# A change to a kernel

A Trainium2 kernel in Tile for eight cores. Each change is traced through the code before it is run; then its result is given, and at the end why.

## The inputs

From the reference program:

~~~python
kernel_name = 'mk_recurrent_d1_jaxref_r8_1856e0'
~~~

The reference program's inputs, by name, type and shape, before any split over the cores:

~~~text
L0_attn_x: bfloat16 [2, 1024, 512]
L0_attn_w_qkv: bfloat16 [1536, 512]
L0_attn_b_qkv: bfloat16 [1536]
L0_attn_w_out: bfloat16 [512, 512]
L0_attn_b_out: bfloat16 [512]
L0_ffn_w_gate: bfloat16 [8, 170, 64]
L0_ffn_w_up: bfloat16 [8, 170, 64]
L0_ffn_w_down: bfloat16 [8, 64, 170]
~~~

## The kernel

This version passes the check below.

~~~python
import numpy as np
import ml_dtypes
import concourse.bass as bass
import concourse.tile as tile
from concourse import replica_groups as rg
from concourse import mybir
from concourse.masks import make_identity
BF = mybir.dt.bfloat16
F32 = mybir.dt.float32
AF = mybir.ActivationFunctionType
ALU = mybir.AluOpType
AX = mybir.AxisListType
def input_shard_spec():
    return {"L0_attn_x": ("core_a", None, None)}
def _oct_struct():
    triples = [(1, 2, 3), (1, 4, 5), (1, 7, 6), (2, 4, 6), (2, 5, 7), (3, 4, 7), (3, 6, 5)]
    s = np.zeros((8, 8, 8), np.int64)
    s[0, 0, 0] = 1
    for i in range(1, 8):
        s[0, i, i] = 1
        s[i, 0, i] = 1
        s[i, i, 0] = -1
    for a, b, c in triples:
        for x, y, z in ((a, b, c), (b, c, a), (c, a, b)):
            s[x, y, z] = 1
            s[y, x, z] = -1
    return s
OCT = _oct_struct()
def _sign(i, k):
    return int(OCT[i ^ k, i, k])
def _tables():
    bf = ml_dtypes.bfloat16
    pos = np.arange(1024, dtype=np.float64)
    kal = np.zeros((4, 5, 4, 2, 1024), np.float32)
    qal = np.zeros((4, 5, 4, 2, 1024), np.float32)
    for r in range(4):
        for g in range(2):
            for j in range(4):
                v = (2.0 ** (-(8 * r + 2 * j + g + 1) / 4.0)) * pos
                a1 = v.astype(bf).astype(np.float64)
                a2 = (v - a1).astype(bf).astype(np.float64)
                a3 = (v - a1 - a2).astype(bf).astype(np.float64)
                kal[r, 0, j, g] = 1.0
                kal[r, 1, j, g] = a1
                kal[r, 2, j, g] = a2
                kal[r, 3, j, g] = a3
                kal[r, 4, j, g] = 1.0
                qal[r, 1:4, j, g] = 1.0
                qal[r, 4, j, g] = -v
    signs = np.zeros((128, 4), np.float32)
    for v, (s0, s1) in enumerate(((1, 1), (1, -1), (-1, 1), (-1, -1))):
        signs[:64, v] = s0
        signs[64:, v] = s1
    mk = np.zeros((128, 640), np.float32)
    for p in range(128):
        mk[p, 385 + p : 512] = -1e30
        mk[p, 512 : 512 + p] = -1e30
    return kal.astype(bf), qal.astype(bf), signs, mk.astype(bf)
VAR = {(1, 1): 0, (1, -1): 1, (-1, 1): 2, (-1, -1): 3}
def kernel(tc, ins, outs):
    nc = tc.nc
    x = ins["L0_attn_x"]
    wqkv = ins["L0_attn_w_qkv"]
    bqkv = ins["L0_attn_b_qkv"]
    wout = ins["L0_attn_w_out"]
    bout = ins["L0_attn_b_out"]
    wg, wu, wd = ins["L0_ffn_w_gate"], ins["L0_ffn_w_up"], ins["L0_ffn_w_down"]
    out = outs[0]
    kal_np, qal_np, signs_np, mk_np = _tables()
    t_kal = nc.inline_tensor(kal_np, name="t_kal")
    t_qal = nc.inline_tensor(qal_np, name="t_qal")
    t_signs = nc.inline_tensor(signs_np, name="t_signs")
    t_mk = nc.inline_tensor(mk_np, name="t_mk")
    groups = [list(range(8))]
    with (
        tc.sbuf_pool(name="const", bufs=1) as cp,
        tc.sbuf_pool(name="work", bufs=2) as wp,
        tc.sbuf_pool(name="pexp", bufs=12) as pp,
        tc.psum_pool(name="ps_s", bufs=5) as ps_s,
        tc.psum_pool(name="ps_o", bufs=1) as ps_o,
        tc.psum_pool(name="ps_m", bufs=2) as ps_m,
    ):
        pid = nc.sync.partition_id()
        r4 = pid % 4
        xt = cp.tile([128, 8, 512], BF, name="xt")
        xv = x[0].rearrange("(t p) d -> p t d", p=128)
        nc.sync.dma_start(out=xt[:, 0:2], in_=xv[:, 0:2])
        nc.scalar.dma_start(out=xt[:, 2:4], in_=xv[:, 2:4])
        nc.sync.dma_start(out=xt[:, 4:6], in_=xv[:, 4:6])
        nc.scalar.dma_start(out=xt[:, 6:8], in_=xv[:, 6:8])
        wq3 = cp.tile([128, 3, 512], BF, name="wq3")
        nc.sync.dma_start(
            out=wq3[:], in_=wqkv.rearrange("(k r) c -> r k c", k=3)[bass.ds(r4 * 128, 128)]
        )
        b3 = cp.tile([128, 3, 1], BF, name="b3")
        nc.sync.dma_start(
            out=b3[:], in_=bqkv.rearrange("(k r o) -> r k o", k=3, o=1)[bass.ds(r4 * 128, 128)]
        )
        mk = cp.tile([128, 640], BF, name="mk")
        nc.sync.dma_start(out=mk[:], in_=t_mk[:])
        ident = cp.tile([128, 128], BF, name="ident")
        eps = cp.tile([128, 1], F32, name="eps")
        nc.gpsimd.memset(eps[:], 1e-5)
        mhalf = cp.tile([128, 4], F32, name="mhalf")
        nc.gpsimd.memset(mhalf[:], -0.5)
        warm = cp.tile([128, 1], F32, name="warm")
        nc.scalar.activation(warm[:], eps[:], AF.Exp)
        make_identity(nc, ident[:])
        kaug = cp.tile([128, 2, 1024], BF, name="kaug")
        nc.gpsimd.memset(kaug[:].rearrange("p g q -> p (g q)").bitcast(F32), 0.0)
        qp = cp.tile([128, 2, 4, 1024], BF, name="qp")
        zeros = cp.tile([128, 512], BF, name="zeros")
        nc.vector.memset(zeros[:].bitcast(F32), 0.0)
        nc.vector.memset(qp[:, 0].rearrange("p j q -> p (j q)").bitcast(F32), 0.0)
        nc.gpsimd.memset(qp[:, 1].rearrange("p j q -> p (j q)").bitcast(F32), 0.0)
        wgu = cp.tile([85, 2, 2, 8, 64], BF, name="wgu")
        for m, w in enumerate((wg, wu)):
            for h in range(2):
                nc.sync.dma_start(out=wgu[:, m, h], in_=w.rearrange("j (h p) d -> h p j d", h=2)[h])
        wdn = cp.tile([128, 4, 170], BF, name="wdn")
        nc.sync.dma_start(out=wdn[:], in_=wd.rearrange("(t j) d o -> (j d) t o", j=2))
        nc.sync.dma_start(
            out=kaug[0:20], in_=t_kal[bass.ds(r4, 1)].rearrange("o r j g q -> (o r j) g q")
        )
        for j in range(4):
            nc.sync.dma_start(
                out=qp[j : 17 + j : 4, :, j],
                in_=t_qal[bass.ds(r4, 1)].rearrange("o r j g q -> (o r) j g q")[:, j],
            )
        signs = cp.tile([128, 4], F32, name="signs")
        nc.sync.dma_start(out=signs[:], in_=t_signs[:])
        ones_f = cp.tile([128, 128], F32, name="ones_f")
        nc.gpsimd.memset(ones_f[:], 1.0)
        ones_r = cp.tile([128, 128], BF, name="ones_r")
        nc.gpsimd.memset(ones_r[:], 0.0)
        nc.gpsimd.memset(ones_r[0:1, :], 1.0)
        mt = cp.tile([128, 8, 2, 128], BF, name="mt")
        vv = cp.tile([128, 8, 8, 18], BF, name="vv")
        nc.gpsimd.memset(vv[:, :, :, 16:18], 1.0)
        bias = cp.tile([128, 4], F32, name="bias")
        def st_tile(shape, dt):
            return ps_s.tile(shape, dt, name="st", tag="s")
        def s_tile(shape, dt):
            return ps_s.tile(shape, dt, name="s", tag="s")
        def m_tile(shape, dt):
            return ps_m.tile(shape, dt, name="m", tag="m")
        rr = [0]
        def h_tile(shape, dt):
            rr[0] ^= 1
            return (s_tile if rr[0] else st_tile)(shape, dt)
        mv = cp.tile([128, 8, 2], F32, name="mv")
        rstd = cp.tile([128, 8], F32, name="rstd")
        nmr = cp.tile([128, 8], F32, name="nmr")
        xn = cp.tile([128, 8, 512], BF, name="xn")
        xnT = cp.tile([128, 4, 1024], BF, name="xnT")
        xoT = cp.tile([128, 4, 4, 256], BF, name="xoT")
        def ln_stats(ts):
            for t in ts:
                st6 = wp.tile([128, 6], F32, name="st6", tag="st6", bufs=4)
                nc.vector.bn_stats(out=st6[:], in_=xt[:, t])
                nc.vector.bn_aggr(out=mv[:, t], in_=st6[:])
        def ln_rstd(a, b):
            ve = wp.tile([128, b - a], F32, name="ve", tag="ve")
            nc.vector.tensor_scalar(ve[:], mv[:, a:b, 1], 1e-5, None, op0=ALU.add)
            nc.gpsimd.tensor_tensor(rstd[:, a:b], ve[:], mhalf[:, 0 : b - a], op=ALU.pow)
        def ln_norm(a, b):
            nc.vector.scalar_tensor_tensor(
                out=nmr[:, a:b], in0=mv[:, a:b, 0], scalar=-1.0, in1=rstd[:, a:b], op0=ALU.mult, op1=ALU.mult
            )
            for t in range(a, b):
                nc.vector.tensor_scalar(
                    xn[:, t], xt[:, t], rstd[:, t : t + 1], nmr[:, t : t + 1], op0=ALU.mult, op1=ALU.add
                )
        busy = ps_o.tile([128, 512], F32, name="busy", tag="ops")
        def keep_warm(n):
            for _ in range(n):
                nc.tensor.matmul(busy[:], zeros[:, 0:128], zeros[:], start=True, stop=True)
        def xT(t):
            if t == 6:
                ps = ps_o.tile([128, 2, 4, 128], BF, name="busy2", tag="ops")
            else:
                ps = s_tile([128, 2, 4, 128], BF)
            for u in range(2):
                for c in range(4):
                    nc.tensor.transpose(ps[:, u, c], xn[:, t + u, 128 * c : 128 * c + 128], ident[:])
            return ps
        wqkT = cp.tile([128, 2, 4, 128], BF, name="wqkT")
        wvT = cp.tile([128, 4, 128], BF, name="wvT")
        perm = ident[:].rearrange("p (j g d) -> p g d j", j=4, g=2)
        permc = cp.tile([128, 128], BF, name="permc")
        def weight_turns():
            for kind in (0, 1):
                ps = h_tile([128, 4, 128], F32)
                for c in range(4):
                    nc.tensor.matmul(
                        ps[:, c].rearrange("p (g d j) -> p g d j", g=2, j=4), wq3[:, kind, 128 * c : 128 * c + 128], perm,
                        start=True, stop=True,
                    )
                nc.scalar.copy(wqkT[:, kind], ps[:])
        def bias_turn():
            ps = h_tile([128, 2], F32)
            nc.tensor.matmul(ps[:], permc[:], b3[:, 0:2].rearrange("p k o -> p (k o)"), start=True, stop=True)
            nc.scalar.copy(bias[:, 0:2], ps[:])
            nc.scalar.mul(bias[:, 3:4], ps[:, 0:1], 0.25)
            nc.gpsimd.tensor_copy(bias[:, 2:3], b3[:, 2])
        def value_turn():
            ps = h_tile([128, 4, 128], BF)
            for c in range(4):
                nc.tensor.transpose(ps[:, c], wq3[:, 2, 128 * c : 128 * c + 128], ident[:])
            nc.scalar.copy(wvT[:], ps[:])
        qd = [cp.tile([128, 1024], BF, name=f"qd{g}") for g in range(2)]
        def o_tile(shape, dt):
            return ps_o.tile(shape, dt, name="early", tag="ops")
        def proj_k(hf):
            cs = slice(512 * hf, 512 * hf + 512)
            ps = (m_tile if hf else h_tile)([128, 512], F32)
            for c in range(4):
                nc.tensor.matmul(ps[:], wqkT[:, 1, c], xnT[:, c, cs], start=(c == 0), stop=(c == 3))
            for g in range(2):
                gs = slice(64 * g, 64 * g + 64)
                if g == 0 or hf == 1:
                    nc.scalar.activation(kaug[64:128, g, cs], ps[gs], AF.Identity, bias=bias[gs, 1:2])
                else:
                    nc.vector.tensor_scalar(kaug[64:128, g, cs], ps[gs], bias[gs, 1:2], None, op0=ALU.add)
        def proj_q(hf):
            cs = slice(512 * hf, 512 * hf + 512)
            ps = (o_tile if hf else h_tile)([128, 512], F32)
            for c in range(4):
                nc.tensor.matmul(ps[:], wqkT[:, 0, c], xnT[:, c, cs], start=(c == 0), stop=(c == 3))
            for g in range(2):
                gs = slice(64 * g, 64 * g + 64)
                if g == 0 or hf == 1:
                    nc.scalar.activation(qd[g][64:128, cs], ps[gs], AF.Identity, bias=bias[gs, 3:4], scale=0.25)
                else:
                    nc.vector.tensor_scalar(
                        qd[g][64:128, cs], ps[gs], bias[gs, 0:1], 0.25, op0=ALU.add, op1=ALU.mult
                    )
            if hf == 0:
                spread_q(0)
        def spread_q(hf):
            cs = slice(512 * hf, 512 * hf + 512)
            for g in range(2):
                for j in range(4):
                    eng = (nc.sync, nc.gpsimd)[j % 2]
                    eng.dma_start(out=qp[64 + j : 128 : 4, g, j, cs], in_=qd[g][64 + j : 128 : 4, cs])
        def proj_v(hf):
            ps = (o_tile if hf else h_tile)([128, 4, 128], F32)
            for u in range(4):
                t = 4 * hf + u
                for c in range(4):
                    nc.tensor.matmul(
                        ps[:, u], xnT[:, c, 128 * t : 128 * t + 128], wvT[:, c], start=(c == 0), stop=(c == 3)
                    )
            nc.scalar.copy(
                vv[:, 4 * hf : 4 * hf + 4, :, 0:16], ps[:].rearrange("p u (h d) -> p u h d", h=8)
            )
        def turn(t, eng):
            ps = xT(t)
            eng(xnT[:, :, 128 * t : 128 * t + 256].rearrange("p c (u q) -> p u c q", u=2), ps[:])
        def own_dma(hf):
            if hf == 0:
                nc.sync.dma_start(out=xoT[:, :, 0, 0:128], in_=xnT[:, :, bass.ds(r4 * 128, 128)])
                return
            for i in range(2):
                nc.sync.dma_start(
                    out=xoT[:, :, 0, 128 + 64 * i : 192 + 64 * i], in_=xnT[:, :, bass.ds(768 - 256 * i + r4 * 64, 64)]
                )
        sums = cp.tile([128, 3], F32, name="sums")
        nc.gpsimd.memset(sums[:], 0.0)
        junk = cp.tile([128, 1024], BF, name="junk")
        mean = cp.tile([128, 3], F32, name="mean")
        thr = cp.tile([128, 3], F32, name="thr")
        inv = cp.tile([128, 3], F32, name="inv")
        off = cp.tile([128, 1], F32, name="off")
        nc.gpsimd.memset(off[:], -192.0)
        shift = cp.tile([128, 1], F32, name="shift")
        nc.gpsimd.memset(shift[:], 192.0)
        prod = cp.tile([128, 2], F32, name="prod")
        zhalf = prod[:, 1:2]
        tgu = cp.tile([85, 2, 2, 512], BF, name="tgu")
        wgu_f = wgu[:].rearrange("p m h j d -> p m h (j d)")
        tdn = cp.tile([128, 4, 192], BF, name="tdn")
        nc.gpsimd.memset(tdn[:, :, 170:192], 192.0)
        tT = cp.tile([128, 4, 2, 2, 170], BF, name="tT")
        aM = cp.tile([128, 4, 512], BF, name="aM")
        aR = cp.tile([128, 4, 512], BF, name="aR")
        woT = cp.tile([128, 4, 512], BF, name="woT")
        def absum(m):
            if m < 2:
                nc.scalar.activation(
                    junk[0:85], wgu[:, m].rearrange("p h j d -> p (h j d)"), AF.Abs, accum_out=sums[0:85, m : m + 1]
                )
                return
            nc.scalar.activation(
                junk[:, 0:680], wdn[:].rearrange("p t o -> p (t o)"), AF.Abs, accum_out=sums[:, 2:3]
            )
        def scales():
            ps = m_tile([128, 3], F32)
            nc.tensor.matmul(ps[:], ones_f[:], sums[:], start=True, stop=True)
            nc.vector.tensor_scalar(mean[:], ps[:], 1.0 / 87040.0, None, op0=ALU.mult)
            nc.vector.tensor_scalar(thr[:], mean[:], 0.5, None, op0=ALU.mult)
            nc.vector.reciprocal(inv[:], mean[:])
            nc.vector.tensor_mul(prod[:, 0:1], mean[:, 0:1], mean[:, 1:2])
            nc.vector.scalar_tensor_tensor(
                out=prod[:, 1:2], in0=prod[:, 0:1], scalar=0.25, in1=mean[:, 2:3], op0=ALU.mult, op1=ALU.mult
            )
        def variants(tt):
            ts = slice(128 * tt, 128 * tt + 128)
            for v in range(1, 4):
                nc.gpsimd.tensor_scalar(
                    xoT[:, :, v, ts], xoT[:, :, 0, ts], signs[:, v : v + 1], 1.0, op0=ALU.mult, op1=ALU.mult
                )
        def prep_gu(m):
            ps = m_tile([128, 4, 2, 86], BF)
            for jp in range(4):
                for h in range(2):
                    nc.tensor.transpose(
                        ps[:, jp, h, 0:85], tgu[:, m, h, 128 * jp : 128 * jp + 128], ident[0:85, 0:85]
                    )
            nc.scalar.activation(
                tT[:, :, 0, m].rearrange("p j (h o) -> p j h o", h=2), ps[:, :, :, 0:85], AF.Identity, bias=off[:]
            )
            nc.sync.dma_start(out=tT[0:64, :, 1, m], in_=tT[64:128, :, 0, m])
            nc.sync.dma_start(out=tT[64:128, :, 1, m], in_=tT[0:64, :, 0, m])
        def prep_wo(c2):
            ps = m_tile([128, 2, 4, 128], BF)
            for u in range(2):
                c = 2 * c2 + u
                for t in range(4):
                    nc.tensor.transpose(ps[:, u, t], wo[:, t, 128 * c : 128 * c + 128], ident[:])
            nc.scalar.copy(woT[:, 2 * c2 : 2 * c2 + 2], ps[:].rearrange("p u t c -> p u (t c)"))
        def prep_dn():
            ps = m_tile([128, 4, 128], BF)
            pr = m_tile([128, 4, 2, 64], F32)
            for t in range(4):
                nc.tensor.transpose(ps[:, t], tdn[:, t, 0:128], ident[:])
            for t in range(4):
                for b in range(2):
                    for u in range(2):
                        jj = b ^ u
                        nc.tensor.matmul(
                            pr[64 * b : 64 * b + 64, t, u], tdn[:, t, 128:192], ident[:, 64 * jj : 64 * jj + 64],
                            start=True, stop=True, skip_group_check=True,
                        )
            psf = ps[:].rearrange("p t c -> p (t c)")
            nc.scalar.activation(aM[:, 0], psf, AF.Identity, bias=off[:])
            nc.scalar.activation(aR[:, 0], pr[:].rearrange("p t u d -> p (t u d)"), AF.Identity, bias=off[:])
            nc.gpsimd.tensor_scalar(aM[:, 1], aM[:, 0], -1.0, 1.0, op0=ALU.mult, op1=ALU.mult)
            nc.gpsimd.tensor_copy(aM[:, 2:4], aM[:, 0:2])
            for v in range(1, 4):
                nc.gpsimd.tensor_scalar(aR[:, v], aR[:, 0], signs[:, v : v + 1], 1.0, op0=ALU.mult, op1=ALU.mult)
        engs = {mybir.EngineType.PE, mybir.EngineType.Activation, mybir.EngineType.DVE}
        manual = tc.manual_schedule(engines=engs)
        manual.__enter__()
        tb4 = nc.tensor.partition_id() // 4 * 4
        nc.gpsimd.tensor_copy(permc[:].rearrange("p (g d j) -> p g d j", g=2, j=4), perm)
        ln_stats([0, 1])
        ln_rstd(0, 2)
        ln_stats([2, 3])
        ln_rstd(2, 4)
        nc.gpsimd.memset(mt[:].rearrange("p t g c -> p (t g c)").bitcast(F32), 0.0)
        ln_norm(0, 2)
        ln_norm(2, 4)
        ln_stats([4])
        keep_warm(14)
        weight_turns()
        turn(0, nc.scalar.copy)
        turn(2, nc.vector.tensor_copy)
        bias_turn()
        ln_stats([5])
        value_turn()
        absum(0)
        keep_warm(3)
        ln_stats([6])
        wo = cp.tile([128, 4, 512], BF, name="wo")
        nc.sync.dma_start(out=wo[:], in_=wout.rearrange("(t p) c -> p t c", p=128))
        xo = cp.tile([128, 2, 512], BF, name="xo")
        nc.sync.dma_start(out=xo[:, 0], in_=x[0, bass.ds(r4 * 128, 128), :])
        for i in range(2):
            nc.sync.dma_start(out=xo[64 * i : 64 * i + 64, 1], in_=x[0, bass.ds(768 - 256 * i + r4 * 64, 64), :])
        bo = cp.tile([128, 512], BF, name="bo")
        nc.gpsimd.memset(bo[:].bitcast(F32), 0.0)
        nc.sync.dma_start(out=bo[0:1, :], in_=bout.rearrange("(o c) -> o c", o=1))
        proj_q(0)
        proj_k(0)
        ln_stats([7])
        ln_rstd(4, 8)
        own_dma(0)
        variants(0)
        proj_v(0)
        absum(2)
        prep_wo(0)
        keep_warm(2)
        absum(1)
        gout = cp.tile([128, 2, 512], F32, name="gout")
        hbs = [cp.tile([128, 8, 128], BF, name=f"hb{t}") for t in range(2)]
        hrs = [cp.tile([128, 4, 2, 64], BF, name=f"hr{t}") for t in range(2)]
        hTs = [cp.tile([128, 12, 128], BF, name=f"hT{t}") for t in range(2)]
        for t in range(2):
            nc.gpsimd.memset(hrs[t][:, :, :, 42:64], 0.0)
        def hparts(tt, k):
            return (hbs[tt][:, k], slice(0, 128)), (hrs[tt][:, k // 2, k % 2, 0:42], slice(128, 170))
        def gate(tt, k):
            ps = m_tile([128, 2, 170], F32)
            for c in range(4):
                J = (2 * c) ^ k
                v = VAR[(_sign(2 * c, k), _sign(2 * c + 1, k))]
                nc.tensor.matmul(
                    ps[:], xoT[:, c, v, 128 * tt : 128 * tt + 128], tT[:, J // 2, J % 2],
                    start=(c == 0), stop=(c == 3),
                )
            th = wp.tile([128, 170], F32, name="th", tag="th", bufs=4)
            nc.scalar.activation(th[:], ps[:, 0], AF.Tanh, scale=thr[:, 0:1])
            if tt == 1 and k >= 7:
                pr = wp.tile([128, 170], F32, name="pr", tag="pr")
                nc.vector.scalar_tensor_tensor(
                    out=pr[:], in0=th[:], scalar=1.0, in1=ps[:, 0], op0=ALU.add, op1=ALU.mult
                )
                for dst, cs in hparts(tt, k):
                    nc.vector.tensor_mul(dst, pr[:, cs], ps[:, 1, cs])
                return
            gu = wp.tile([128, 2, 170], F32, name="gu", tag="gu", bufs=4)
            nc.scalar.copy(gu[:], ps[:])
            pr = wp.tile([128, 170], F32, name="pr", tag="pr")
            nc.gpsimd.tensor_mul(pr[:], gu[:, 0], gu[:, 1])
            pt_ = wp.tile([128, 170], F32, name="pt_", tag="pt_")
            nc.gpsimd.tensor_mul(pt_[:], pr[:], th[:])
            for dst, cs in hparts(tt, k):
                nc.gpsimd.tensor_add(dst, pt_[:, cs], pr[:, cs])
        def hturn(tt, q):
            ps = m_tile([128, 6, 128], BF)
            for u in range(6):
                n = 6 * q + u
                src = hbs[tt][:, n] if n < 8 else hrs[tt][:, n - 8].rearrange("p a o -> p (a o)")
                nc.tensor.transpose(ps[:, u], src, ident[:])
            (nc.vector.tensor_copy if tt else nc.scalar.copy)(hTs[tt][:, 6 * q : 6 * q + 6], ps[:])
        def down(tt, kk):
            ps = m_tile([128, 128], F32)
            out2 = ps[:].rearrange("p (a d) -> p a d", a=2)
            mm = []
            for n in range(12):
                blocks = []
                for k in (2 * kk, 2 * kk + 1):
                    if n < 8:
                        blocks.append((n ^ k) + (0 if _sign(n, k) > 0 else 8))
                    else:
                        i = 2 * (n - 8)
                        blocks.append((i ^ k) + 8 * VAR[(_sign(i, k), _sign(i + 1, k))])
                src = (aM if n < 8 else aR)[:].rearrange("p s (j d) -> p (s j) d", d=64)
                b0, b1 = blocks
                if n < 8 and b1 < b0:
                    b1 += 16
                if b1 > b0:
                    mm.append((out2, n, src[:, b0 : b1 + 1 : b1 - b0]))
                else:
                    mm.append((out2[:, 0], n, src[:, b0]))
                    mm.append((out2[:, 1], n, src[:, b1]))
            for x, (dst, n, rhs) in enumerate(mm):
                nc.tensor.matmul(
                    dst, hTs[tt][:, n], rhs, start=(x == 0), stop=(x == len(mm) - 1), skip_group_check=True
                )
            tz = wp.tile([128, 128], F32, name="tz", tag="tz")
            nc.scalar.activation(tz[:], ps[:], AF.Tanh, scale=zhalf)
            nc.vector.scalar_tensor_tensor(
                out=gout[:, tt, 128 * kk : 128 * kk + 128], in0=tz[:], scalar=1.0, in1=ps[:], op0=ALU.add, op1=ALU.mult
            )
        def tern_shift(m):
            if m == 0:
                nc.scalar.activation(tgu[:, m], wgu_f[:, m], AF.Identity, scale=inv[0:85, m : m + 1], bias=shift[0:85])
            else:
                nc.gpsimd.tensor_scalar(tgu[:, m], wgu_f[:, m], inv[0:85, m : m + 1], 192.0, op0=ALU.mult, op1=ALU.add)
        def tern_clip(m):
            nc.vector.tensor_scalar(tgu[:, m], tgu[:, m], 193.0, 191.0, op0=ALU.min, op1=ALU.max)
        def dn_shift():
            nc.gpsimd.tensor_scalar(tdn[:, :, 0:170], wdn[:], inv[:, 2:3], 192.0, op0=ALU.mult, op1=ALU.add)
        def dn_clip():
            nc.vector.tensor_scalar(tdn[:, :, 0:170], tdn[:, :, 0:170], 193.0, 191.0, op0=ALU.min, op1=ALU.max)
        def ffn_pieces():
            P = [(prep_gu, 0), (prep_gu, 1), (prep_dn,)] + [(gate, 0, k) for k in range(8)]
            P += [(gate, 1, 0), None, (gate, 1, 1), (hturn, 0, 0), (gate, 1, 2), (hturn, 0, 1)]
            P += [(down, 0, k) for k in range(4)]
            P += [(gate, 1, k) for k in range(3, 8)] + [None, (hturn, 1, 0), (hturn, 1, 1)]
            P += [(down, 1, k) for k in range(4)]
            return P
        XW = (128, 128, 64)
        osend = [cp.tile([128, 8, w], BF, name=f"osend{h}") for h, w in enumerate(XW)]
        orecv = [cp.tile([128, 8, w], BF, name=f"orecv{h}") for h, w in enumerate(XW)]
        nc.gpsimd.memset(osend[1][:, :, 0:64], 0.0)
        def s_banks(c):
            if c == 0:
                return [[(0, 0, 128, 0), (1, 0, 256, 128)]]
            if c == 1:
                return [[(0, 0, 384, 0)], [(1, 0, 512, 0)]]
            if c == 2:
                return [[(0, 0, 512, 0)], [(1, 0, 512, 0)], [(0, 512, 128, 0), (1, 512, 256, 128)]]
            return [[(0, 0, 512, 0)], [(1, 0, 512, 0)], [(0, 512, 384, 0)], [(1, 512, 512, 0)]]
        pms = {}
        def s_bank(c, g, segs, j):
            ps = s_tile([128, 512], F32)
            for i, (u, lo, n, off) in enumerate(segs):
                q0 = 128 * (2 * c + u)
                nc.tensor.matmul(
                    ps[:, off : off + n], qp[:, g, j, q0 : q0 + 128], kaug[:, g, lo : lo + n], start=(i == 0),
                    stop=True, skip_group_check=True,
                )
            for u, lo, n, off in segs:
                if c < 2:
                    if (c, g) not in pms:
                        pms[c, g] = wp.tile([128, 2, 4], F32, name="pm1", tag="pm1")
                    dst = pms[c, g][:, u, j : j + 1]
                else:
                    if (c, g) not in pms:
                        pms[c, g] = wp.tile([128, 2, 4, 2], F32, name="pm", tag="pm")
                    dst = pms[c, g][:, u, j, lo // 512 : lo // 512 + 1]
                if lo + n == 128 * (2 * c + u) + 128:
                    mj = wp.tile([128, 512], BF, name="mj", tag="mj")
                    nc.vector.tensor_tensor_reduce(
                        out=mj[:, 0:n], in0=ps[:, off : off + n], in1=mk[:, 512 - n : 512], scale=1.0, scalar=-3e38,
                        op0=ALU.add, op1=ALU.max, accum_out=dst,
                    )
                else:
                    nc.vector.tensor_reduce(out=dst, in_=ps[:, off : off + n], axis=AX.X, op=ALU.max)
        def max_combine(c, g):
            if c >= 2:
                nc.vector.tensor_reduce(
                    out=mt[:, 2 * c : 2 * c + 2, g, 0:4],
                    in_=pms[c, g][:], axis=AX.X, op=ALU.max, negate=True,
                )
            else:
                nc.vector.tensor_scalar(mt[:, 2 * c : 2 * c + 2, g, 0:4], pms[c, g][:], -1.0, None, op0=ALU.mult)
        def max_post(c, g, eng2=nc.sync):
            ps = m_tile([128, 2, 128], BF)
            for u in range(2):
                nc.tensor.transpose(ps[:, u], mt[:, 2 * c + u, g], ident[:])
            mr = wp.tile([4, 256], BF, name="mr", tag="mr")
            nc.vector.tensor_copy(mr[:], ps[0:4].rearrange("p u q -> p (u q)"))
            for j in range(4):
                eng = nc.sync if j % 2 == 0 else eng2
                eng.dma_start(out=qp[j : j + 1, g, j, 256 * c : 256 * c + 256], in_=mr[j : j + 1])
        def st_unit(c, g, j, kp):
            ps = st_tile([128, 512], F32)
            for kk in range(2):
                kb = 2 * kp + kk
                q0 = 256 * c + (128 if (kp == c and kk == 1) else 0)
                n = 256 * (c + 1) - q0
                nc.tensor.matmul(
                    ps[:, 256 * kk : 256 * kk + n], kaug[:, g, 128 * kb : 128 * kb + 128],
                    qp[:, g, j, q0 : q0 + n], start=(kk == 0), stop=(kp < c), skip_group_check=True,
                )
            return ps
        def st_exp(c, g, j, kp, ps):
            w = 512 if kp < c else 384
            if kp == c:
                for kk in range(2):
                    nc.tensor.matmul(
                        ps[:, 256 * kk : 256 * kk + 128], ident[:], mk[:, 512:640], start=False, stop=True,
                        skip_group_check=True,
                    )
            pt = pp.tile([128, 512], BF, name="pt", tag="pt")
            nc.scalar.activation(pt[:, 0:w], ps[:, 0:w], AF.Exp)
            return pt
        def pv(c, g, j, kp, pt, ops):
            for kk in range(2):
                kb = 2 * kp + kk
                for u in range(1 if (kp == c and kk == 1) else 0, 2):
                    col = 256 * kk + (0 if (kp == c and kk == 1) else 128 * u)
                    nc.tensor.matmul(
                        ops[:, u, 2 * j + g, 0:17], pt[:, col : col + 128], vv[:, kb, 2 * j + g, 0:17],
                        start=False, stop=False, skip_group_check=True,
                    )
        def norm_heads(on, ops, a, b):
            rc = wp.tile([128, 2, 8, 1], F32, name="rc", tag="rc")
            nc.vector.reciprocal(rc[:, :, a:b], ops[:, :, a:b, 16:17])
            nc.vector.tensor_mul(
                on[:, :, a:b], ops[:, :, a:b, 0:16], rc[:, :, a:b].to_broadcast([128, 2, b - a, 16])
            )
        lasts = []
        def norm_chunk(c, ops):
            on = lasts.pop() if lasts else wp.tile([128, 2, 8, 16], BF, name="on", tag="on")
            norm_heads(on, ops, 7 if c == 3 else 0, 8)
            return on
        def send_chunk(c, on):
            ps = m_tile([128, 2, 128], BF)
            for u in range(2):
                nc.tensor.transpose(ps[:, u], on[:, u].rearrange("p h d -> p (h d)"), ident[:])
            src = ps[:].rearrange("p (o u) f -> p o (u f)", o=1).to_broadcast([128, 2, 256])
            if c < 2:
                dst = osend[0][:].rearrange("p (b s) f -> p b s f", b=2)[:, :, 2 * c : 2 * c + 2]
            else:
                dst = osend[c - 1][:, :, XW[c - 1] - 64 :].rearrange("p (b s) f -> p b s f", b=2)
                src = src.rearrange("p b (s f) -> p b s f", f=64)
            if c < 2:
                src = src.rearrange("p b (s f) -> p b s f", f=128)
            nc.vector.tensor_scalar(dst, src, bias[:, 2:3], None, op0=ALU.add)
        def exchange_half(h):
            with tc.collective(replica_groups=groups, shared_outs=[orecv[h][:]], sems=1) as cc:
                (recv,) = cc.sems
                inc = cc.remote_dma_broadcast_einops(
                    orecv[h][:], osend[h][:], remote_sem=recv, rearrange="R p S f -> S p R f"
                )
                cc.wait_inc(recv, inc, acquire=[orecv[h][:]])
        def out_matmuls(ps, h, cs):
            M = XW[h]
            nc.tensor.matmul(ps, ones_r[:, 0:M], bo[:, cs], start=True, stop=False, skip_group_check=True)
            for R in range(4):
                nc.tensor.matmul(
                    ps, orecv[h][:, bass.ds(tb4 + R, 1)].rearrange("p o f -> p (o f)"), woT[:, R, cs],
                    start=False, stop=(R == 3), skip_group_check=True,
                )
        def out_steps(ps, h):
            for cs in (slice(0, 256), slice(256, 512)):
                nc.tensor.matmul(ps[:, cs], ones_r[:], bo[:, cs], start=True, stop=False, skip_group_check=True)
                yield
                for R in range(4):
                    nc.tensor.matmul(
                        ps[:, cs], orecv[h][:, bass.ds(tb4 + R, 1)].rearrange("p o f -> p (o f)"), woT[:, R, cs],
                        start=False, stop=(R == 3), skip_group_check=True,
                    )
                    yield
        def finish_half(h, parts, engs, early=None):
            n = 512 // parts
            M = XW[h]
            w = 64 if h else 128
            tt = min(h, 1)
            rs = slice(M - w, M)
            first = (0, 512, 768)[h]
            yos = [cp.tile([128, n], BF, name=f"yown{h}{i}") for i in range(parts)]
            yas = [cp.tile([128, 8, n], BF, name=f"yall{h}{i}") for i in range(parts)]
            with tc.collective(replica_groups=groups, shared_outs=[t[rs] for t in yas], sems=parts) as cc:
                incs = []
                for i in range(parts):
                    cs = slice(n * i, n * i + n)
                    ps = early or m_tile([128, n], F32)
                    if early is None:
                        out_matmuls(ps[0:M], h, cs)
                    sg = wp.tile([128, n], BF, name="sg", tag="sg")
                    nc.vector.scalar_tensor_tensor(
                        out=sg[rs], in0=ps[rs], scalar=zhalf[rs], in1=gout[rs, tt, cs], op0=ALU.mult, op1=ALU.mult
                    )
                    nc.vector.tensor_add(
                        yos[i][rs], sg[rs], xo[rs, tt, cs]
                    )
                    incs.append(
                        cc.remote_dma_broadcast_einops(
                            yas[i][rs], yos[i][rs], remote_sem=cc.sems[i], repeat="R p f -> S p R f"
                        )
                    )
                for i in range(parts):
                    cc.wait_inc(cc.sems[i], incs[i], acquire=[yas[i][rs]])
            if h == 1:
                late.append(lambda: store(h, parts, n, w, rs, first, yas, engs))
            else:
                store(h, parts, n, w, rs, first, yas, engs)
        yl = [cp.tile([128, 8, 256], BF, name=f"yl{i}") for i in range(2)]
        def finish_last():
            for t in yl:
                nc.gpsimd.memset(t[:].rearrange("p r f -> p (r f)").bitcast(F32), 0.0)
            rs = slice(0, 64)
            yos = [cp.tile([128, 256], BF, name=f"yown2{i}") for i in range(2)]
            with tc.collective(replica_groups=groups, shared_outs=[t[rs] for t in yl], sems=2) as cc:
                for i in range(2):
                    cs = slice(256 * i, 256 * i + 256)
                    ps = m_tile([128, 256], F32)
                    out_matmuls(ps[rs], 2, cs)
                    sg = wp.tile([128, 256], BF, name="sg", tag="sg")
                    nc.vector.scalar_tensor_tensor(
                        out=sg[rs], in0=ps[rs], scalar=zhalf[rs], in1=gout[rs, 1, cs], op0=ALU.mult, op1=ALU.mult
                    )
                    nc.vector.tensor_add(yos[i][rs], sg[rs], xo[rs, 1, cs])
                for arm in tc.SwitchCoreId([mybir.EngineType.Pool]):
                    rank = arm.logical % 8
                    first = arm.logical - rank
                    phys = [rg.logical_to_physical_core_id(first + r, arm.node_id_4) for r in range(8)]
                    masks = [rg.get_dma_mask_from_physical(p, phys[0]) for p in phys]
                    to = rg.PhysicalAddress.from_phys(phys[0], node_id=arm.node_id_4)
                    for i in range(2):
                        cc.remote_dma(
                            yl[i][rs, rank], yos[i][rs], remote_sem=cc.sems[i], pid=to.pnc, routing_id=to.rid,
                            dma_engine_mask=masks[rank],
                        )
                    if rank == 0:
                        for i in range(2):
                            cc.wait_inc(
                                cc.sems[i], sum(bin(m).count("1") for m in masks), acquire=[yl[i][rs]]
                            )
            store(2, 2, 256, 64, rs, 768, yl, (nc.sync, nc.gpsimd))
        late = []
        def store(h, parts, n, w, rs, first, yas, engs):
            for i in range(parts):
                cs = slice(n * i, n * i + n)
                for b in range(2):
                    engs[b].dma_start(
                        out=out[b, first : first + 4 * w, cs].rearrange("(r p) d -> p r d", p=w),
                        in_=yas[i][rs, 4 * b : 4 * b + 4],
                    )
        def fill_gen():
            for p in ffn_pieces():
                if p is not None:
                    p[0](*p[1:])
                yield
        order = (0, 1, 2, 3)
        steps = [(c, g) for c in order for g in range(2)]
        units = [(c, g, j, kp) for c, g in steps[:-1] for kp in range(c + 1) for j in range(4)]
        units += [(3, 1, j, kp) for j in range(4) for kp in range(4)]
        sbanks = [(c, g, i, j) for c, g in steps for i in range(len(s_banks(c))) for j in range(4)]
        fill = fill_gen()
        opss = {}
        posts, sends, pend = [], [], []
        state = {"s": 0}
        now = [0]
        def do_s():
            if state["s"] == len(sbanks):
                return
            c, g, i, j = sbanks[state["s"]]
            state["s"] += 1
            s_bank(c, g, s_banks(c)[i], j)
            if i == len(s_banks(c)) - 1 and j == 3:
                max_combine(c, g)
                posts.append((now[0] + (2 if c < 2 else 3), c, g))
        def do_pv(c, g, j, kp, pt):
            if c not in opss:
                opss[c] = ps_o.tile([128, 2, 8, 17], F32, name="ops", tag="ops")
                nc.tensor.matmul(
                    opss[c][:].rearrange("p a b d -> p (a b d)"), zeros[:, 0:128], zeros[:, 0:272], start=True, stop=False,
                    skip_group_check=True,
                )
            pv(c, g, j, kp, pt, opss[c])
            if (c, g, j, kp) == (3, 1, 2, 3):
                lasts.append(wp.tile([128, 2, 8, 16], BF, name="on", tag="on"))
                norm_heads(lasts[0], opss[c], 0, 7)
            if (g, j, kp) == (1, 3, c):
                sends.append((now[0] + 5, c, norm_chunk(c, opss[c])))
        def do_send():
            _, c, on = sends.pop(0)
            send_chunk(c, on)
            if c > 0:
                exchange_half(c - 1)
            if c == 3:
                nc.scalar.copy(warm[:], osend[2][:, 0, 0:1])
                late.pop()()
        for _ in range(4):
            do_s()
        ln_norm(4, 8)
        scales()
        max_post(*posts.pop(0)[1:], nc.gpsimd)
        turn(4, nc.vector.tensor_copy)
        turn(6, nc.scalar.copy)
        tern_shift(0)
        tern_shift(1)
        do_s()
        proj_q(1)
        proj_k(1)
        dn_shift()
        for _ in range(3):
            do_s()
        own_dma(1)
        variants(1)
        proj_v(1)
        prep_wo(1)
        max_post(*posts.pop(0)[1:], nc.gpsimd)
        spread_q(1)
        tern_clip(0)
        tern_clip(1)
        dn_clip()
        for _ in range(2):
            do_s()
        S_MARKS = ((0, 10), (9, 24), (18, 36), (30, 48), (43, 64), (58, 80))
        F_MARKS = ((0, 0), (1, 1), (4, 3), (6, 3), (22, 15), (50, 26), (75, 36))
        def ramp(marks, i):
            for (a, x), (b, y) in zip(marks, marks[1:]):
                if i <= b:
                    return x + -(-(y - x) * (i - a) // (b - a))
            return marks[-1][1]
        def tick(n):
            ps = s_tile([128, 256], F32)
            for _ in range(n):
                nc.tensor.matmul(ps[:], zeros[:, 0:128], zeros[:, 0:256], start=True, stop=True)
        NF = len(ffn_pieces())
        filled = 0
        LAG = 3
        hold = 0
        for i, (c, g, j, kp) in enumerate(units):
            now[0] = i
            pt = st_exp(c, g, j, kp, st_unit(c, g, j, kp))
            while posts and posts[0][0] <= i:
                max_post(*posts.pop(0)[1:])
            while sends and sends[0][0] <= i:
                do_send()
            if i in (41, 70):
                early = m_tile([128, 512], F32)
                mms = out_steps(early, int(i == 70))
            if i in (41, 42):
                for _ in range(5):
                    next(mms)
            if 70 <= i <= 74:
                next(mms), next(mms)
            if i in (42, 74):
                h = int(i == 74)
                finish_half(h, 1, (nc.scalar, nc.scalar) if h else (nc.gpsimd, nc.gpsimd), early)
            pend.append((c, g, j, kp, pt))
            want_s = ramp(S_MARKS, i + 1)
            want_f = ramp(F_MARKS, i + 1)
            while True:
                more = False
                if state["s"] < min(want_s, len(sbanks)):
                    do_s()
                    more = True
                if filled < min(want_f, NF):
                    next(fill, None)
                    filled += 1
                    more = True
                if not more:
                    break
            n = 0
            while len(pend) > LAG and n < 2 and i >= hold:
                last = pend[0][1:4] == (1, 3, pend[0][0])
                do_pv(*pend.pop(0))
                n += 1
                if last:
                    hold = i + 4
        while pend:
            do_pv(*pend.pop(0))
        tick(3)
        while sends:
            do_send()
        tick(8)
        manual.__exit__(None, None, None)
        finish_last()
~~~

## The check

Each version is built for the chip and then run in the instruction-level simulator with its race detector on. The run must end, and the outputs must be finite and agree with the reference within bounds. A version can fail by a data race, a semaphore race, a deadlock, NaN or inf, wrong values, a read of memory that it has not written, or a refusal by the build. The simulator fills memory that was never written with NaN and refuses most reads of bytes that still belong to an earlier tile. Tile gives a tile its slot at its first write; tiles of one tag take their slots in the order in which the code first writes them, while other ready work may be reordered; a deadlock over slots is found when the kernel is built.

## Change 1, to the kernel above

~~~diff
--- before.py
+++ after.py
@@ -175,6 +175,10 @@
         def keep_warm(n):
             for _ in range(n):
                 nc.tensor.matmul(busy[:], zeros[:, 0:128], zeros[:], start=True, stop=True)
+        def tick(n):
+            ps = s_tile([128, 256], F32)
+            for _ in range(n):
+                nc.tensor.matmul(ps[:], zeros[:, 0:128], zeros[:, 0:256], start=True, stop=True)
         def xT(t):
             if t == 6:
                 ps = ps_o.tile([128, 2, 4, 128], BF, name="busy2", tag="ops")
@@ -741,20 +745,24 @@
         for _ in range(4):
             do_s()
         ln_norm(4, 8)
-        scales()
+        keep_warm(5)
         max_post(*posts.pop(0)[1:], nc.gpsimd)
+        do_s()
         turn(4, nc.vector.tensor_copy)
         turn(6, nc.scalar.copy)
+        do_s()
+        scales()
         tern_shift(0)
         tern_shift(1)
-        do_s()
+        tick(3)
         proj_q(1)
         proj_k(1)
         dn_shift()
-        for _ in range(3):
+        for _ in range(2):
             do_s()
         own_dma(1)
         variants(1)
+        tick(3)
         proj_v(1)
         prep_wo(1)
         max_post(*posts.pop(0)[1:], nc.gpsimd)
@@ -771,10 +779,6 @@
                 if i <= b:
                     return x + -(-(y - x) * (i - a) // (b - a))
             return marks[-1][1]
-        def tick(n):
-            ps = s_tile([128, 256], F32)
-            for _ in range(n):
-                nc.tensor.matmul(ps[:], zeros[:, 0:128], zeros[:, 0:256], start=True, stop=True)
         NF = len(ffn_pieces())
         filled = 0
         LAG = 3
~~~

### Trace

1. The diff, hunk by hunk.
   - Hunk 1 moves the definition of `tick` up, next to `keep_warm`. It touches tag "s" (5 slots) and `zeros`.
   - Hunk 2 replaces `scales()` with `keep_warm(5)`, which touches `busy`, tag "ops" (1 slot).
   - It moves one `do_s()` ahead of `turn(4)` and one behind `turn(6)`, and puts `scales()` (tag "m", 2 slots) after them.
   - It adds `tick(3)` before `proj_q(1)`, cuts the loop from 3 to 2, and adds `tick(3)` before `proj_v(1)`.
   - Hunk 3 deletes the old definition.

2. Names. `tick` calls `s_tile` and reads `zeros`; both are defined above the new place. The remaining callers, `tick(3)` and `tick(8)` at the end, see the same function. The body is unchanged: [128,256] fp32 is 1024 bytes, within one 2 KiB bank, with bf16 operands from SBUF. These operands are legal.

3. Is `busy` still the holder of the only "ops" slot at `keep_warm(5)`? It is first written by `keep_warm(14)`. The next tiles of that tag are `busy2`, written in `xT(6)`, then `early` in `proj_q(1)` and in `proj_v(1)`, then `ops`. `proj_q(0)` and `proj_v(0)` take `h_tile`, since `(o_tile if hf else h_tile)` has hf=0. So nothing of that tag is written between the first and the last `keep_warm`, and `turn(6)` comes two calls after `keep_warm(5)`. The release of `busy` depends on its last accessor, which precedes `busy2` on the tensor queue. No wait points backwards.

4. Count of score banks. Before: 4+1+3 = 8. After: 4+1+1+2 = 8. `sbanks` begins with c=0, g=0, j=0..3, then g=1, j=0..3. The first four calls end with `max_combine(0, 0)` and one entry in `posts`, which the first `max_post` pops. Calls 5, 6, 7 and 8 are g=1, j=0, 1, 2, 3; the eighth makes the second entry. The second `max_post` comes after `prep_wo(1)`, so its `pop(0)` finds an entry.

5. Are the operands of the earlier `do_s` calls written? For c=0, g=1 the lhs is `qp[:, 1, j, 0:256]` in two blocks and the rhs is `kaug[:, 1, 0:256]`. `proj_q(0)` with `spread_q(0)` writes qp rows 64..127, columns 0..511; `proj_k(0)` writes kaug columns 0..511. All are issued earlier in program order, so Tile orders them. Neither `turn(4)` nor `turn(6)` supplies these columns.

6. Readers of `scales()`. `inv` is read by `tern_shift(0)`, `tern_shift(1)` and `dn_shift`, all after the new place. `thr` and `zhalf` are read in `gate`, `down` and the finishing steps, later still. Its input `sums` comes from `absum(0)`, `absum(2)` and `absum(1)`, all earlier. The arithmetic is untouched.

7. Slots of tag "s". The order is now s0..s3, s4 (g1 j0), the `turn(4)` tile, s5, tick, s6, s7, tick, then c=1. With five slots, s4 can reuse the slot left by `proj_v(0)`, released by a scalar copy; the `turn(4)` tile needs s0 released, s5 needs s1, the first tick s2, s6 s3, s7 s4, and the second tick the `turn(4)` tile. Each release is a vector reduction or copy issued earlier in that engine's fixed order. The tick tiles have only tensor accessors, so the next holder follows them on the same engine. No cycle appears.

8. Could the fixed engine orders cross? Vector: reductions of s0..s3, `ln_norm(4, 8)`, the `mr` copy, s4, the `turn(4)` copy, s5, `scales`. Tensor: s0..s3, keep_warm, max_post transposes, s4, turn 4, turn 6, s5, the scales matmul, tick, `proj_q(1)`. Scalar: the turn 6 copy, `tern_shift(0)`, the `proj_q(1)` activations. Tensor's `proj_q(1)` wants the turn 6 copy, which stands before `tern_shift(0)`. Every wait points to an earlier call.

9. Tag "m": `prep_wo(0)`, `max_post`, `scales`, `proj_k(1)`, `prep_wo(1)`, `max_post`. Two slots suffice: `scales` waits on the `prep_wo(0)` copy and `proj_k(1)` on the `mr` copy, both issued before.

10. PSUM hazards. Could a tick matmul hit a bank still being read? The Trainium skill says that two engines on one bank and quadrant collide. The tick has its own tile, gated by the previous holder's release as in step 7. Its `start=True` clears bits only in that bank, and later users begin with start=True or are transposes.

11. Row writes by `max_post(0,0)` go to `qp[j, 0, j, 0:256]`, while s4 and s5 read g=1. They are disjoint, and `pm1` and `mj` keep their order.

12. Weighing: no fault was found. The riskiest new access is `keep_warm(5)` writing `busy` in the single "ops" slot; it is closed by `busy2` first being written in the later `turn(6)`. The forecast is a pass.

Verdict before the run: it passes the check (chance of passing: 93 in 100).

### Result

The version passed the check.

## Why change 1 passed

A near version deadlocked:

~~~text
concourse.bass_interp.DeadlockException: Deadlock detected!
Tile busy2_454 (needed by I-455, InstMatmult from kernel.py::185) is waiting for a slot of tag 'ops' of pool 'ps_o' (bufs=1); all of that tag's slots are held by busy_172.
If the tiles on a line above must be live at the same time, raise bufs= for their tag or give some of them another tag.
Core 0, ins I-456, InstMatmult from kernel.py::185 deadlocked waiting for instruction I-455, InstMatmult from kernel.py::185 to start in instruction I-456
Core 0, ins I-457, InstMatmult from kernel.py::185 deadlocked waiting for instruction I-456, InstMatmult from kernel.py::185 to start in instruction I-457
[cut]
~~~

From that version to this one:

~~~diff
--- before.py
+++ after.py
@@ -176,4 +176,8 @@
             for _ in range(n):
                 nc.tensor.matmul(busy[:], zeros[:, 0:128], zeros[:], start=True, stop=True)
+        def tick(n):
+            ps = s_tile([128, 256], F32)
+            for _ in range(n):
+                nc.tensor.matmul(ps[:], zeros[:, 0:128], zeros[:, 0:256], start=True, stop=True)
         def xT(t):
             if t == 6:
@@ -751,5 +755,5 @@
         tern_shift(0)
         tern_shift(1)
-        keep_warm(2)
+        tick(3)
         proj_q(1)
         proj_k(1)
@@ -759,5 +763,5 @@
         own_dma(1)
         variants(1)
-        keep_warm(2)
+        tick(3)
         proj_v(1)
         prep_wo(1)
@@ -776,8 +780,4 @@
                     return x + -(-(y - x) * (i - a) // (b - a))
             return marks[-1][1]
-        def tick(n):
-            ps = s_tile([128, 256], F32)
-            for _ in range(n):
-                nc.tensor.matmul(ps[:], zeros[:, 0:128], zeros[:, 0:256], start=True, stop=True)
         NF = len(ffn_pieces())
         filled = 0
~~~

The change could most easily have broken at the single "ops" slot, because `ps_o` has `bufs=1`. `busy` holds that slot from `keep_warm(14)` until its last matmul. `turn(6)` calls `xT(6)`, which first writes `busy2` under the same tag.

The new `keep_warm(5)` stands before `turn(6)`. The new warm-up work after it is `tick(3)`, twice, and writes `ps = s_tile([128, 256], F32)` in the five-slot tag "s". So every access to `busy` precedes `busy2` in the tensor engine's fixed order, and the slot can be released.

The near version differs by having `keep_warm(2)` in place of each `tick(3)`. Those matmuls write `busy[:]` after `turn(6)`. The tensor order under `tc.manual_schedule` includes PE, so they stand behind the transposes of `busy2`, which need the slot that `busy` cannot leave until they have run. The message says this: `busy2_454` needed by `I-455` waits for tag 'ops', "all of that tag's slots are held by busy_172".

The deciding rule, that a tile keeps its slot until its last accessor, comes from Tile's release behaviour and is confirmed by the message. Tile found that deadlock while building, so no program reached a chip.

The trace in hindsight. The forecast was right. Step 3 decided it: no "ops" tile comes between the first and last `keep_warm`, and the last one precedes `busy2`.

Step 3 has one false count. It says "`turn(6)` comes two calls after `keep_warm(5)`"; the calls following it are `max_post`, `do_s`, `turn(4)`, `turn(6)`, so it is the fourth. The conclusion stands.

Recounted and correct are step 4's eight banks, step 7's reuse at distance five (s4 after `proj_v(0)`, the second tick after the `turn(4)` tile) and step 9's two "m" slots. The pass settles the doubts of steps 7 to 9 about slots and crossed engine orders in the build. It settles nothing about PSUM collisions on a chip.

To carry over. When warm-up matmuls are added to a fixed engine order, find the tile they write and its tag's slot count, and check that its last write precedes the first write of the next tile that needs its slot.
